# A change to a kernel

A Trainium2 kernel in Tile for eight cores. Each change is traced through the code before it is run; then its result is given, and at the end why.

## The inputs

From the reference program:

~~~python
kernel_name = 'mk_flamingo_gated_d1_seqx_r2_9602ef'
~~~

The reference program's inputs, by name, type and shape, before any split over the cores:

~~~text
x: bfloat16 [4, 1024, 1024]
ctx_1024: bfloat16 [4, 1024, 512]
g_xattn: bfloat16 [1]
g_ffn: bfloat16 [1]
L0_xattn_Wq: bfloat16 [128, 512]
L0_xattn_bq: bfloat16 [128]
L0_xattn_Wk: bfloat16 [128, 512]
L0_xattn_bk: bfloat16 [128]
L0_ffn_W: bfloat16 [1024, 1024]
L0_ffn_b: bfloat16 [1024]
L0_ffn_lora_A: bfloat16 [8, 16, 1024]
L0_ffn_lora_B: bfloat16 [8, 1024, 16]
L0_ffn_gate_w: bfloat16 [8, 1024]
L0_ffn_gate_b: bfloat16 [8]
~~~

## The kernel

This version passes the check below.

~~~python
import concourse.bass as bass
import concourse.tile as tile
from concourse import mybir
from concourse.libnrt import (
    PhysicalAddress,
    get_dma_mask_from_physical,
    logical_to_physical_core_id,
)
from concourse.masks import make_identity
BF = mybir.dt.bfloat16
F32 = mybir.dt.float32
F32R = mybir.dt.float32r
ALU = mybir.AluOpType
ACTF = mybir.ActivationFunctionType
AX = mybir.AxisListType
POOL = mybir.EngineType.Pool
def input_shard_spec():
    bat = ("core_a", "core_b")
    all8 = ("core_a", "core_b", "hbm")
    return {
        "x": (bat, "hbm", None),
        "ctx_1024": (bat, "hbm", None),
        "L0_ffn_W": (all8, None),
        "L0_ffn_lora_A": (all8, None, None),
        "L0_ffn_lora_B": (None, all8, None),
        "L0_ffn_gate_w": (all8, None),
    }
def _bcast(ap, n):
    return ap.rearrange("(o d) -> o d", o=1).to_broadcast([128, n])
def kernel(tc, ins, outs):
    nc = tc.nc
    out = outs[0]
    x, ctx = ins["x"], ins["ctx_1024"]
    FW = 146
    PB = 8 * FW
    PAY = PB + 128
    pieces = [(lt, 512 * j, 512) for lt in range(3) for j in range(2)]
    pieces += [(3, 256 * j, 256) for j in range(4)]
    NP = len(pieces)
    with (
        tc.sbuf_pool(name="const", bufs=1) as cp,
        tc.sbuf_pool(name="work", bufs=2) as wp,
        tc.sbuf_pool(name="small", bufs=4) as sp,
        tc.psum_pool(name="pst", bufs=2) as pst,
    ):
        KT_own = cp.tile([128, 512], F32R, name="KT_own")
        KT_sib = cp.tile([128, 512], F32R, name="KT_sib")
        PT_own = [cp.tile([128, 2, 8, 128], BF, name=f"PT_own{i}") for i in range(2)]
        PT_sib = [cp.tile([128, 2, 8, 128], BF, name=f"PT_sib{i}") for i in range(2)]
        pay = cp.tile([128, PAY], BF, name="pay")
        WT = cp.tile([128, 8, PAY], BF, name="WT")
        ots = [cp.tile([128, pieces[i][2]], BF, name=f"ot{i}") for i in range(NP)]
        recv = [cp.tile([128, 7, pieces[i][2]], BF, name=f"recv{i}") for i in range(NP)]
        nc.scalar.preload_act_table_set("natural_log_exp_and_others")
        ctx_sb = cp.tile([128, 4, 512], BF, name="ctx_sb")
        ctx_v = ctx.rearrange("b (t p) c -> p (b t) c", p=128)
        wqk = cp.tile([128, 2, 512], BF, name="wqk")
        bqk = cp.tile([128, 2], BF, name="bqk")
        gts = cp.tile([128, 2], BF, name="gts")
        x_sb = cp.tile([128, 4, 2, 512], BF, name="x_sb")
        W_sb = cp.tile([128, 1024], BF, name="W_sb")
        ag = cp.tile([17, 1024], BF, name="ag")
        lb = cp.tile([128, 8, 16], BF, name="lb")
        b_sb = cp.tile([128, 1024], BF, name="b_sb")
        gb_sb = cp.tile([128, 8], BF, name="gb_sb")
        ident = cp.tile([128, 128], BF, name="ident")
        warm = cp.tile([128, 512], BF, name="warm")
        eps = cp.tile([128, 1], F32, name="eps")
        iota8 = cp.tile([128, 8], F32, name="iota8")
        bg = cp.tile([128, 1024], F32, name="bg")
        x1 = [cp.tile([128, 1024], F32, name=f"x1_{i}") for i in range(4)]
        wT = cp.tile([128, 2, 4, 128], BF, name="wT")
        cT = cp.tile([128, 2, 4, 256], BF, name="cT")
        QT = cp.tile([128, 512], F32R, name="QT")
        bqf = cp.tile([128, 2], F32, name="bqf")
        th = cp.tile([128, 2], F32, name="th")
        ng1 = cp.tile([128, 1], F32, name="ng1")
        xT = cp.tile([128, 4, 8, 128], BF, name="xT")
        pay_f = pay[:, 0:PB].rearrange("p (q f) -> p q f", q=8)
        nc.scalar.dma_start(wqk[:, 0], ins["L0_xattn_Wk"][:, :])
        for i in range(2):
            nc.sync.dma_start(ctx_sb[:, 2 * i : 2 * i + 2], ctx_v[:, 2 * i : 2 * i + 2])
        nc.scalar.dma_start(wqk[:, 1], ins["L0_xattn_Wq"][:, :])
        make_identity(nc, ident[:])
        with nc.allow_non_contiguous_dma("bias columns"):
            nc.gpsimd.dma_start(bqk[:, 0:1], ins["L0_xattn_bk"].rearrange("(d o) -> d o", o=1))
            nc.gpsimd.dma_start(bqk[:, 1:2], ins["L0_xattn_bq"].rearrange("(d o) -> d o", o=1))
        nc.gpsimd.dma_start(gts[:, 0:1], _bcast(ins["g_xattn"], 1))
        nc.gpsimd.dma_start(gts[:, 1:2], _bcast(ins["g_ffn"], 1))
        nc.sync.dma_start(W_sb[:], ins["L0_ffn_W"][:, :])
        pid_sp = nc.sync.partition_id()
        h_sp = pid_sp % 2
        x_v = x.rearrange("b (t p) c -> p (b t) c", p=128)
        def load_x(eng, h, u):
            for j in range(2):
                off = h * 512 if j == 0 else 512 - h * 512
                eng.dma_start(x_sb[:, 2 * u : 2 * u + 2, j, :], x_v[:, 2 * u : 2 * u + 2, bass.ds(off, 512)])
        load_x(nc.sync, h_sp, 0)
        nc.sync.dma_start(lb[:], ins["L0_ffn_lora_B"].rearrange("e o r -> o e r"))
        nc.sync.dma_start(ag[0:16], ins["L0_ffn_lora_A"].rearrange("e r d -> (e r) d"))
        nc.sync.dma_start(ag[16:17], ins["L0_ffn_gate_w"][:, :])
        nc.vector.memset(warm[:], 0.0)
        nc.vector.memset(eps[:], 1e-5)
        nc.vector.memset(pay_f[:, :, 145:146], 0.0)
        order = {mybir.EngineType.PE, mybir.EngineType.Activation, mybir.EngineType.DVE, POOL, mybir.EngineType.SP}
        with (
            tc.collective(
                replica_groups=[list(range(8))],
                shared_outs=[KT_sib[:], WT[:]] + [t[:] for t in PT_sib] + [t[:] for t in recv],
                sems=5 + NP,
            ) as cc,
            tc.manual_schedule(engines=order),
        ):
            s_w, s_k, s_p0, s_p1, s_l = cc.sems[:5]
            s_out = cc.sems[5:]
            def route(arm, t):
                me = arm.logical % 8
                ph = logical_to_physical_core_id(
                    arm.logical - me + t, arm.node_id_4, trn_type="TRN2"
                )
                pa = PhysicalAddress.from_phys(ph, node_id=arm.node_id_4)
                return pa, get_dma_mask_from_physical(arm.pa.phys, ph)
            def send_sib(dst, src, sem):
                counts = set()
                for arm in tc.SwitchCoreId([POOL]):
                    pa, mask = route(arm, (arm.logical % 8) ^ 1)
                    cc.remote_dma(
                        dst, src, remote_sem=sem, pid=pa.pnc, routing_id=pa.rid, dma_engine_mask=mask
                    )
                    counts.add(mask.bit_count())
                (n,) = counts
                return n
            def send_out(i, src):
                for arm in tc.SwitchCoreId([POOL]):
                    me = arm.logical % 8
                    if me == 0:
                        total = 0
                        for r in range(1, 8):
                            ph = logical_to_physical_core_id(
                                arm.logical + r, arm.node_id_4, trn_type="TRN2"
                            )
                            total += get_dma_mask_from_physical(ph, arm.pa.phys).bit_count()
                        cc.wait_inc(s_out[i], total, acquire=[recv[i][:]])
                    else:
                        pa, mask = route(arm, 0)
                        cc.remote_dma(
                            recv[i][:, me - 1],
                            src,
                            remote_sem=s_out[i],
                            pid=pa.pnc,
                            routing_id=pa.rid,
                            dma_engine_mask=mask,
                            local_sem=s_l,
                        )
                        if i == NP - 1:
                            cc.wait_inc(
                                s_l,
                                NP * mask.bit_count(),
                                acquire_for_writing=[t[:] for t in ots],
                                block_collective=True,
                            )
            h_dve = nc.vector.partition_id() % 2
            h_act = nc.scalar.partition_id() % 2
            def w_t(j, eng):
                pw = pst.tile([128, 4, 128], BF, name="tp")
                for c in range(4):
                    nc.tensor.transpose(pw[:, c], wqk[:, j, c * 128 : (c + 1) * 128], ident[:])
                if eng == 0:
                    nc.vector.tensor_copy(wT[:, j], pw[:])
                else:
                    nc.scalar.copy(wT[:, j], pw[:])
            def c_t(g):
                for h in range(2):
                    pc = pss.tile([128, 2, 2, 128], BF, name="ct")
                    for t in range(2):
                        for c in range(2):
                            cc_ = (2 * h + c) * 128
                            nc.tensor.transpose(pc[:, c, t], ctx_sb[:, 2 * g + t, cc_ : cc_ + 128], ident[:])
                    nc.vector.tensor_copy(cT[:, g, 2 * h : 2 * h + 2], pc[:].rearrange("p c t n -> p c (t n)"))
            def proj(pk, j, src, dst, g, eng):
                for c in range(4):
                    nc.tensor.matmul(pk[:], wT[:, j, c], src(c), start=(c == 0), stop=(c == 3))
                d = dst[:, g * 256 : (g + 1) * 256]
                if eng == 0:
                    nc.vector.tensor_scalar(
                        out=d, in0=pk[:], scalar1=bqf[:, j : j + 1], scalar2=None, op0=ALU.add
                    )
                else:
                    nc.scalar.activation(d, pk[:], ACTF.Identity, bias=bqf[:, j : j + 1], scale=1.0)
            def proj_k(g):
                pk = psm.tile([128, 256], F32, name="mm")
                proj(pk, 0, lambda c: cT[:, g, c], KT_own, g, 1 - g)
            def proj_q(g):
                pk = pst.tile([128, 256], F32, name="tp")
                proj(pk, 1, lambda c: cT[:, g, c], QT, g, g)
            with (
                tc.psum_pool(name="psk", bufs=2, reuse_waits="tile") as psm,
                tc.psum_pool(name="pss", bufs=4, reuse_waits="tile") as pss,
            ):
                wps = psm.tile([128, 512], F32, name="mm")
                for i in range(5):
                    nc.tensor.matmul(wps[:], warm[:, 0:128], warm[:], start=True, stop=True)
                c_t(0)
                w_t(0, 0)
                c_t(1)
                nc.vector.tensor_copy(bqf[:], bqk[:])
                proj_k(0)
                proj_k(1)
                w_t(1, 1)
                n_p = send_sib(KT_sib[:], KT_own[:], s_k)
                proj_q(0)
                proj_q(1)
                nc.scalar.activation(th[:], gts[:], ACTF.Exp, scale=2.0)
                nc.vector.tensor_scalar_add(th[:], th[:], 1.0)
                nc.vector.reciprocal(th[:], th[:])
                nc.vector.tensor_scalar(out=th[:], in0=th[:], scalar1=-2.0, scalar2=1.0, op0=ALU.mult, op1=ALU.add)
                nc.vector.tensor_scalar(out=ng1[:], in0=th[:, 0:1], scalar1=-1.0, scalar2=None, op0=ALU.mult)
                load_x(nc.scalar, h_act, 1)
                cc.wait_inc(s_k, n_p, acquire=[KT_sib[:]])
                nc.gpsimd.dma_start(b_sb[:], _bcast(ins["L0_ffn_b"], 1024))
                nc.gpsimd.dma_start(gb_sb[:], _bcast(ins["L0_ffn_gate_b"], 8))
            def x_t(j, u):
                pt = pst.tile([128, 2, 4, 128], BF, name="tp")
                for t in range(2):
                    for k in range(4):
                        nc.tensor.transpose(
                            pt[:, t, k], x_sb[:, 2 * u + t, j, k * 128 : (k + 1) * 128], ident[:]
                        )
                return pt
            def x_e(j, u, pt, eng):
                dst = xT[:, 2 * u : 2 * u + 2, 4 * j : 4 * j + 4]
                if eng == 0:
                    nc.vector.tensor_copy(dst, pt)
                else:
                    nc.scalar.copy(dst, pt)
            def pay_w():
                pwt = pst.tile([128, 8, 128], BF, name="tp")
                for q in range(8):
                    nc.tensor.transpose(pwt[:, q], W_sb[:, q * 128 : (q + 1) * 128], ident[:])
                return pwt
            def pay_t():
                pt = pst.tile([128, 272], BF, name="tp")
                pag = pt[:, 0:144].rearrange("p (q f) -> p q f", q=8)
                for q in range(8):
                    nc.tensor.transpose(pag[:, q, 0:17], ag[:, q * 128 : (q + 1) * 128], ident[0:17, 0:17])
                nc.tensor.transpose(pt[:, 144:272], lb[:].rearrange("p e r -> p (e r)"), ident[:])
                return pag, pt[:, 144:272]
            def pay_evac(pwt, pag, plb):
                nc.scalar.activation(pay_f[:, :, 0:128], pwt[:], ACTF.Copy, scale=th[:, 1:2])
                nc.scalar.copy(pay_f[:, :, 128:145], pag[:, :, 0:17])
                nc.scalar.activation(pay[:, PB:PAY], plb, ACTF.Copy, scale=th[:, 1:2])
            def pay_send():
                return cc.remote_dma_broadcast_einops(
                    WT[:], pay[:], remote_sem=s_w, repeat="R p f -> S p R f"
                )
            def xm_mm(lt, j, pm, gs=(0, 1)):
                PT = (PT_own, PT_sib)[j]
                for g in gs:
                    for k in range(8):
                        nc.tensor.matmul(
                            pm[:, g * 256 : (g + 1) * 256].rearrange("p (a b) -> p a b", a=2),
                            xT[:, lt, k],
                            PT[g][:, :, (k + 4 * j) % 8],
                            start=(k == 0),
                            stop=(k == 7),
                        )
            xmv, xrs = {}, {}
            def x_mean_act(lt):
                mv = sp.tile([128, 2], F32, name="mva")
                scr = wp.tile([128, 1024], BF, name="x1n")
                nc.scalar.activation(
                    scr[:], x_sb[:, lt].rearrange("p a b -> p (a b)"), ACTF.Copy, scale=-1.0 / 1024,
                    accum_out=mv[:, 1:2],
                )
                xmv[lt] = mv
            def x_var_act(lt):
                mv = xmv[lt]
                ss = sp.tile([128, 1], F32, name="ss")
                scr = wp.tile([128, 1024], BF, name="x1n")
                nc.scalar.activation(
                    scr[:], x_sb[:, lt].rearrange("p a b -> p (a b)"), ACTF.Square, bias=mv[:, 1:2],
                    scale=1.0, accum_out=ss[:],
                )
                rs = sp.tile([128, 1], F32, name="rsa")
                nc.scalar.activation(rs[:], ss[:], ACTF.Ln, bias=eps[:], scale=1.0 / 1024)
                nc.scalar.activation(rs[:], rs[:], ACTF.Exp, scale=-0.5)
                nc.scalar.activation(mv[:, 0:1], mv[:, 1:2], ACTF.Copy, scale=-1.0)
                xrs[lt] = rs
            with tc.psum_pool(name="psb", bufs=3, reuse_waits="tile") as psb:
                pes, nms, Ps, sms, pts = {}, {}, {}, {}, {}
                def e_own(qt):
                    pes[qt] = psb.tile([128, 2, 512], F32, name="big")
                    q0 = QT[:, qt * 128 : (qt + 1) * 128]
                    nc.tensor.matmul(pes[qt][:, 0], q0, KT_own[:], start=True, stop=True)
                def e_sib(qt):
                    q0 = QT[:, qt * 128 : (qt + 1) * 128]
                    nc.tensor.matmul(pes[qt][:, 1], q0, KT_sib[:], start=True, stop=True)
                def mx_own(qt):
                    nms[qt] = sp.tile([128, 2], F32, name="nm")
                    nc.vector.tensor_reduce(
                        out=nms[qt][:, 0:1], in_=pes[qt][:, 0], axis=AX.X, op=ALU.max, negate=True
                    )
                def mx_sib(qt):
                    nc.vector.tensor_reduce(
                        out=nms[qt][:, 1:2], in_=pes[qt][:, 1], axis=AX.X, op=ALU.max, negate=True
                    )
                    nc.vector.tensor_tensor(
                        out=nms[qt][:, 0:1], in0=nms[qt][:, 0:1], in1=nms[qt][:, 1:2], op=ALU.min
                    )
                def mx_all(qt):
                    nms[qt] = sp.tile([128, 2], F32, name="nm")
                    nc.vector.tensor_reduce(
                        out=nms[qt][:, 0:1], in_=pes[qt][:], axis=AX.XY, op=ALU.max, negate=True
                    )
                def exp(qt):
                    P = wp.tile([128, 1024], BF, name="P")
                    sm = sp.tile([128, 1], F32, name="sm")
                    nc.scalar.activation(
                        P[:], pes[qt][:].rearrange("p a b -> p (a b)"), ACTF.Exp, bias=nms[qt][:, 0:1], scale=1.0,
                        accum_out=sm[:],
                    )
                    Ps[qt], sms[qt] = P, sm
                def nrm(qt):
                    sc = sp.tile([128, 1], F32, name="sc")
                    nc.vector.reciprocal(sc[:], sms[qt][:])
                    nc.vector.tensor_scalar(
                        out=Ps[qt][:], in0=Ps[qt][:], scalar1=sc[:], scalar2=th[:, 0:1], op0=ALU.mult, op1=ALU.mult
                    )
                def p_t(qt):
                    pt = pst.tile([128, 8, 128], BF, name="tp")
                    for k in range(8):
                        nc.tensor.transpose(pt[:, k], Ps[qt][:, k * 128 : (k + 1) * 128], ident[:])
                    pts[qt] = pt
                def p_e(qt, eng):
                    dst = PT_own[qt // 2][:, qt % 2]
                    if eng == 0:
                        nc.vector.tensor_copy(dst, pts[qt][:])
                    else:
                        nc.scalar.copy(dst, pts[qt][:])
                e_own(0)
                e_own(1)
                mx_own(0)
                mx_own(1)
                e_own(2)
                x0 = x_t(0, 0)
                x_e(0, 0, x0[:], 1)
                pwt = pay_w()
                plds = pay_t()
                e_sib(0)
                e_sib(1)
                e_sib(2)
                mx_sib(0)
                mx_own(2)
                mx_sib(1)
                pay_evac(pwt, *plds)
                x0 = x_t(1, 0)
                exp(0)
                mx_sib(2)
                exp(1)
                nrm(0)
                p_t(0)
                e_own(3)
                e_sib(3)
                x_e(1, 0, x0[:], 0)
                exp(2)
                nrm(1)
                p_t(1)
                mx_all(3)
                p_e(0, 0)
                xu = psb.tile([128, 2, 2, 4, 128], BF, name="big")
                for j in range(2):
                    for t in range(2):
                        for k in range(4):
                            nc.tensor.transpose(
                                xu[:, j, t, k], x_sb[:, 2 + t, j, k * 128 : (k + 1) * 128], ident[:]
                            )
                exp(3)
                p_e(1, 0)
                send_sib(PT_sib[0][:], PT_own[0][:], s_p0)
                nrm(2)
                p_t(2)
                p_e(2, 1)
                nrm(3)
                p_t(3)
                p_e(3, 0)
                send_sib(PT_sib[1][:], PT_own[1][:], s_p1)
                n_w = pay_send()
                x_mean_act(0)
                x_var_act(0)
                x_e(0, 1, xu[:, 0], 1)
                x_e(1, 1, xu[:, 1], 1)
            nc.gpsimd.iota(
                iota8[:], [[1, 8]], base=0, channel_multiplier=0, allow_small_or_imprecise_dtypes=True
            )
            nc.gpsimd.tensor_scalar(
                out=bg[:], in0=b_sb[:], scalar1=th[:, 1:2], scalar2=0.0, op0=ALU.mult, op1=ALU.add
            )
            cc.wait_inc(s_p0, n_p, acquire=[PT_sib[0][:]])
            cc.wait_inc(s_p1, n_p, acquire=[PT_sib[1][:]])
            cc.wait_inc(s_w, n_w, acquire=[WT[:]])
            def stats(src, tag):
                st = sp.tile([128, 2, 6], F32, name="st" + tag)
                for j in range(2):
                    nc.vector.bn_stats(st[:, j], src[:, 512 * j : 512 * j + 512])
                mv = sp.tile([128, 2], F32, name="mv" + tag)
                nc.vector.bn_aggr(mv[:], st[:].rearrange("p a b -> p (a b)"))
                rs = sp.tile([128, 1], F32, name="rs" + tag)
                nc.scalar.activation(rs[:], mv[:, 1:2], ACTF.Ln, bias=eps[:], scale=1.0)
                nc.scalar.activation(rs[:], rs[:], ACTF.Exp, scale=-0.5)
                return mv, rs
            xnb, st1, x1bs, X1Ts, xgTs = {}, {}, {}, {}, {}
            def x_stats(lt):
                xmv[lt], xrs[lt] = stats(x_sb[:, lt].rearrange("p a b -> p (a b)"), "x")
            def xm_ev(lt, j, pm):
                cols = bass.ds(h_dve * 512 if j == 0 else 512 - h_dve * 512, 512)
                nc.vector.scalar_tensor_tensor(
                    out=x1[lt][:, cols], in0=pm[:], scalar=xrs[lt][:], in1=x_sb[:, lt, j], op0=ALU.mult, op1=ALU.add
                )
                if j == 0:
                    st1[lt] = sp.tile([128, 2, 6], F32, name="st1")
                nc.vector.bn_stats(st1[lt][:, j], x1[lt][:, cols])
            def xm(lt, j):
                pm = psm.tile([128, 512], F32, name="mm")
                xm_mm(lt, j, pm)
                xm_ev(lt, j, pm)
            def ln(lt):
                mv = sp.tile([128, 2], F32, name="mv1")
                nc.vector.bn_aggr(mv[:], st1[lt][:].rearrange("p a b -> p (a b)"))
                rs = sp.tile([128, 1], F32, name="rs1")
                nc.scalar.activation(rs[:], mv[:, 1:2], ACTF.Ln, bias=eps[:], scale=1.0)
                nc.scalar.activation(rs[:], rs[:], ACTF.Exp, scale=-0.5)
                nm = sp.tile([128, 1], F32, name="nm1")
                nc.vector.tensor_scalar(out=nm[:], in0=mv[:, 0:1], scalar1=-1.0, scalar2=None, op0=ALU.mult)
                nc.scalar.activation(nm[:], nm[:], ACTF.Copy, scale=rs[:])
                nb = sp.tile([128, 1], F32, name="nb")
                nc.vector.tensor_scalar(
                    out=nb[:], in0=xmv[lt][:, 0:1], scalar1=xrs[lt][:], scalar2=ng1[:], op0=ALU.mult, op1=ALU.mult
                )
                xnb[lt] = nb
                x1n = wp.tile([128, 1024], BF, name="x1n")
                x1b = cp.tile([128, 1024], F32, name=f"x1b{lt}")
                st1[lt] = (x1n,)
                x1bs[lt] = x1b
                nc.scalar.activation(x1n[:, 0:512], x1[lt][:, 0:512], ACTF.Identity, bias=nm[:], scale=rs[:])
                nc.vector.tensor_scalar(
                    out=x1n[:, 512:1024], in0=x1[lt][:, 512:1024],
                    scalar1=mv[:, 0:1], scalar2=rs[:], op0=ALU.subtract, op1=ALU.mult,
                )
            def addb(lt):
                nc.gpsimd.tensor_tensor(out=x1bs[lt][:], in0=x1[lt][:], in1=bg[:], op=ALU.add)
            def x1_t(lt):
                pt = pst.tile([128, 8, 128], BF, name="tp")
                for k in range(8):
                    nc.tensor.transpose(pt[:, k], st1[lt][0][:, k * 128 : (k + 1) * 128], ident[:])
                X1T = wp.tile([128, 8, 128], BF, name="X1T")
                nc.scalar.copy(X1T[:], pt[:])
                X1Ts[lt] = X1T
            def xa(lt):
                pxa = pso.tile([128, 8, 17], F32, name="pxa", bufs=1)
                for k in range(8):
                    nc.tensor.matmul(
                        pxa[:], X1Ts[lt][:, k], WT[:, :, k * FW + 128 : k * FW + 145], start=(k == 0), stop=(k == 7)
                    )
                lg = sp.tile([128, 8], F32, name="lg")
                nc.vector.tensor_tensor(out=lg[:], in0=pxa[:, :, 16], in1=gb_sb[:], op=ALU.add)
                m8 = sp.tile([128, 8], F32, name="m8")
                i8 = sp.tile([128, 8], mybir.dt.uint32, name="i8")
                nc.vector.max_with_indices(m8[:], i8[:], lg[:])
                i2 = sp.tile([128, 2], F32, name="i2")
                nc.vector.tensor_copy(i2[:], i8[:, 0:2])
                e = sp.tile([128, 1], F32, name="e")
                nc.scalar.activation(e[:], m8[:, 0:1], ACTF.Exp, bias=m8[:, 1:2], scale=-1.0)
                gb = sp.tile([128, 8], F32, name="gb")
                nc.vector.tensor_scalar(
                    out=gb[:], in0=iota8[:], scalar1=i2[:, 1:2], scalar2=e[:], op0=ALU.is_equal, op1=ALU.mult
                )
                ga = sp.tile([128, 8], F32, name="ga")
                nc.vector.scalar_tensor_tensor(
                    out=ga[:], in0=iota8[:], scalar=i2[:, 0:1], in1=gb[:], op0=ALU.is_equal, op1=ALU.add
                )
                den = sp.tile([128, 1], F32, name="den")
                nc.vector.tensor_scalar_add(den[:], e[:], 1.0)
                nc.vector.reciprocal(den[:], den[:])
                xg = sp.tile([128, 8, 16], BF, name="xg")
                nc.vector.scalar_tensor_tensor(
                    out=xg[:], in0=pxa[:, :, 0:16], scalar=den[:],
                    in1=ga[:].unsqueeze(2).to_broadcast([128, 8, 16]), op0=ALU.mult, op1=ALU.mult,
                )
                xgTs[lt] = xg
            def xg_t(lt):
                pg = pst.tile([128, 128], BF, name="tp")
                nc.tensor.transpose(pg[:], xgTs[lt][:].rearrange("p e r -> p (e r)"), ident[:])
                xgT = sp.tile([128, 128], BF, name="xgT")
                nc.vector.tensor_copy(xgT[:], pg[:])
                xgTs[lt] = xgT
            pos = {}
            def w_mm(i, ks=range(8)):
                lt, c0, cw = pieces[i]
                r0, nr = c0 // 128, cw // 128
                if ks[0] == 0:
                    po = pso.tile([128, 512], F32, name="po")
                    pos[i] = (po, po[:, 0:cw].rearrange("p (a b) -> p a b", a=nr))
                for k in ks:
                    nc.tensor.matmul(
                        pos[i][1], X1Ts[lt][:, k], WT[:, r0 : r0 + nr, k * FW : k * FW + 128],
                        start=(k == 0), stop=False,
                    )
            def w_out(i, ev=True):
                lt, c0, cw = pieces[i]
                r0, nr = c0 // 128, cw // 128
                nc.tensor.matmul(pos[i][1], xgTs[lt][:], WT[:, r0 : r0 + nr, PB:PAY], start=False, stop=True)
                if ev:
                    w_ev(i)
            def w_ev(i):
                lt, c0, cw = pieces[i]
                ot = ots[i]
                nc.vector.scalar_tensor_tensor(
                    out=ot[:], in0=pos[i][0][:, 0:cw], scalar=xnb[lt][:], in1=x1bs[lt][:, c0 : c0 + cw],
                    op0=ALU.add, op1=ALU.add,
                )
                send_out(i, ot[:])
                ov = out.rearrange("b (h t p) c -> t p (b h) c", h=2, p=128)[lt]
                cols = slice(c0, c0 + cw)
                nc.sync.dma_start(ov[:, 0, cols], ot[:], cond=(pid_sp == 0))
                nc.sync.dma_start(ov[:, 1:8, cols], recv[i][:], cond=(pid_sp == 0))
            with (
                tc.psum_pool(name="psm", bufs=2, reuse_waits="tile") as psm,
                tc.psum_pool(name="pso", bufs=3, reuse_waits="tile") as pso,
            ):
                x_stats(1)
                xm(0, 0)
                x_mean_act(2)
                x_var_act(2)
                xm(1, 0)
                xm(0, 1)
                ln(0)
                addb(0)
                x_mean_act(3)
                x_var_act(3)
                xm(2, 0)
                xm(1, 1)
                x1_t(0)
                ln(1)
                addb(1)
                pm3 = psm.tile([128, 512], F32, name="mm")
                xm_mm(3, 0, pm3)
                xa(0)
                w_mm(0)
                x1_t(1)
                w_mm(1, range(0, 1))
                xg_t(0)
                w_mm(1, range(1, 3))
                xm_ev(3, 0, pm3)
                w_out(0)
                xm(2, 1)
                ln(2)
                addb(2)
                w_mm(1, range(3, 8))
                w_out(1)
                xa(1)
                w_mm(2)
                x1_t(2)
                w_mm(3, range(0, 1))
                xg_t(1)
                w_mm(3, range(1, 3))
                w_out(2)
                xm(3, 1)
                ln(3)
                addb(3)
                w_mm(3, range(3, 8))
                w_out(3)
                xa(2)
                w_mm(4)
                x1_t(3)
                w_mm(5, range(0, 1))
                xg_t(2)
                w_mm(5, range(1, 3))
                w_out(4)
                w_mm(5, range(3, 8))
                w_out(5)
                xa(3)
                w_mm(6)
                w_mm(7)
                w_mm(8, range(0, 2))
                xg_t(3)
                w_mm(8, range(2, 5))
                w_out(6)
                w_out(7)
                w_mm(8, range(5, 8))
                w_out(8)
                w_mm(9)
                w_out(9)
~~~

## The check

Each version is built for the chip and then run in the instruction-level simulator with its race detector on. The run must end, and the outputs must be finite and agree with the reference within bounds. A version can fail by a data race, a semaphore race, a deadlock, NaN or inf, wrong values, a read of memory that it has not written, or a refusal by the build. The simulator fills memory that was never written with NaN and refuses most reads of bytes that still belong to an earlier tile. Tile gives a tile its slot at its first write; tiles of one tag take their slots in the order in which the code first writes them, while other ready work may be reordered; a deadlock over slots is found when the kernel is built.

## Change 1, to the kernel above

~~~diff
--- before.py
+++ after.py
@@ -84,9 +84,10 @@
         make_identity(nc, ident[:])
         with nc.allow_non_contiguous_dma("bias columns"):
             nc.gpsimd.dma_start(bqk[:, 0:1], ins["L0_xattn_bk"].rearrange("(d o) -> d o", o=1))
-            nc.gpsimd.dma_start(bqk[:, 1:2], ins["L0_xattn_bq"].rearrange("(d o) -> d o", o=1))
         nc.gpsimd.dma_start(gts[:, 0:1], _bcast(ins["g_xattn"], 1))
         nc.gpsimd.dma_start(gts[:, 1:2], _bcast(ins["g_ffn"], 1))
+        with nc.allow_non_contiguous_dma("bias columns"):
+            nc.gpsimd.dma_start(bqk[:, 1:2], ins["L0_xattn_bq"].rearrange("(d o) -> d o", o=1))
         nc.sync.dma_start(W_sb[:], ins["L0_ffn_W"][:, :])
         pid_sp = nc.sync.partition_id()
         h_sp = pid_sp % 2
@@ -189,10 +190,22 @@
                     nc.scalar.activation(d, pk[:], ACTF.Identity, bias=bqf[:, j : j + 1], scale=1.0)
             def proj_k(g):
                 pk = psm.tile([128, 256], F32, name="mm")
-                proj(pk, 0, lambda c: cT[:, g, c], KT_own, g, 1 - g)
+                proj(pk, 0, lambda c: cT[:, g, c], KT_own, g, 0)
             def proj_q(g):
-                pk = pst.tile([128, 256], F32, name="tp")
+                pk = psm.tile([128, 256], F32, name="mm")
                 proj(pk, 1, lambda c: cT[:, g, c], QT, g, g)
+            def pay_w():
+                pwt = pst.tile([128, 8, 128], BF, name="tp")
+                for q in range(8):
+                    nc.tensor.transpose(pwt[:, q], W_sb[:, q * 128 : (q + 1) * 128], ident[:])
+                return pwt
+            def pay_t():
+                pt = pst.tile([128, 272], BF, name="tp")
+                pag = pt[:, 0:144].rearrange("p (q f) -> p q f", q=8)
+                for q in range(8):
+                    nc.tensor.transpose(pag[:, q, 0:17], ag[:, q * 128 : (q + 1) * 128], ident[0:17, 0:17])
+                nc.tensor.transpose(pt[:, 144:272], lb[:].rearrange("p e r -> p (e r)"), ident[:])
+                return pag, pt[:, 144:272]
             with (
                 tc.psum_pool(name="psk", bufs=2, reuse_waits="tile") as psm,
                 tc.psum_pool(name="pss", bufs=4, reuse_waits="tile") as pss,
@@ -203,18 +216,19 @@
                 c_t(0)
                 w_t(0, 0)
                 c_t(1)
-                nc.vector.tensor_copy(bqf[:], bqk[:])
+                nc.vector.tensor_copy(bqf[:, 0:1], bqk[:, 0:1])
                 proj_k(0)
+                w_t(1, 1)
                 proj_k(1)
-                w_t(1, 1)
                 n_p = send_sib(KT_sib[:], KT_own[:], s_k)
-                proj_q(0)
-                proj_q(1)
+                pwt = pay_w()
                 nc.scalar.activation(th[:], gts[:], ACTF.Exp, scale=2.0)
                 nc.vector.tensor_scalar_add(th[:], th[:], 1.0)
                 nc.vector.reciprocal(th[:], th[:])
                 nc.vector.tensor_scalar(out=th[:], in0=th[:], scalar1=-2.0, scalar2=1.0, op0=ALU.mult, op1=ALU.add)
-                nc.vector.tensor_scalar(out=ng1[:], in0=th[:, 0:1], scalar1=-1.0, scalar2=None, op0=ALU.mult)
+                nc.vector.tensor_copy(bqf[:, 1:2], bqk[:, 1:2])
+                proj_q(0)
+                proj_q(1)
                 load_x(nc.scalar, h_act, 1)
                 cc.wait_inc(s_k, n_p, acquire=[KT_sib[:]])
                 nc.gpsimd.dma_start(b_sb[:], _bcast(ins["L0_ffn_b"], 1024))
@@ -233,20 +247,9 @@
                     nc.vector.tensor_copy(dst, pt)
                 else:
                     nc.scalar.copy(dst, pt)
-            def pay_w():
-                pwt = pst.tile([128, 8, 128], BF, name="tp")
-                for q in range(8):
-                    nc.tensor.transpose(pwt[:, q], W_sb[:, q * 128 : (q + 1) * 128], ident[:])
-                return pwt
-            def pay_t():
-                pt = pst.tile([128, 272], BF, name="tp")
-                pag = pt[:, 0:144].rearrange("p (q f) -> p q f", q=8)
-                for q in range(8):
-                    nc.tensor.transpose(pag[:, q, 0:17], ag[:, q * 128 : (q + 1) * 128], ident[0:17, 0:17])
-                nc.tensor.transpose(pt[:, 144:272], lb[:].rearrange("p e r -> p (e r)"), ident[:])
-                return pag, pt[:, 144:272]
-            def pay_evac(pwt, pag, plb):
+            def pay_evac_w(pwt):
                 nc.scalar.activation(pay_f[:, :, 0:128], pwt[:], ACTF.Copy, scale=th[:, 1:2])
+            def pay_evac_t(pag, plb):
                 nc.scalar.copy(pay_f[:, :, 128:145], pag[:, :, 0:17])
                 nc.scalar.activation(pay[:, PB:PAY], plb, ACTF.Copy, scale=th[:, 1:2])
             def pay_send():
@@ -304,6 +307,7 @@
                     nc.vector.tensor_reduce(
                         out=nms[qt][:, 1:2], in_=pes[qt][:, 1], axis=AX.X, op=ALU.max, negate=True
                     )
+                def comb(qt):
                     nc.vector.tensor_tensor(
                         out=nms[qt][:, 0:1], in0=nms[qt][:, 0:1], in1=nms[qt][:, 1:2], op=ALU.min
                     )
@@ -322,10 +326,10 @@
                     Ps[qt], sms[qt] = P, sm
                 def nrm(qt):
                     sc = sp.tile([128, 1], F32, name="sc")
-                    nc.vector.reciprocal(sc[:], sms[qt][:])
-                    nc.vector.tensor_scalar(
-                        out=Ps[qt][:], in0=Ps[qt][:], scalar1=sc[:], scalar2=th[:, 0:1], op0=ALU.mult, op1=ALU.mult
-                    )
+                    nc.gpsimd.tensor_scalar(
+                        out=sc[:], in0=th[:, 0:1], scalar1=sms[qt][:], scalar2=None, op0=ALU.divide
+                    )
+                    nc.vector.tensor_scalar(out=Ps[qt][:], in0=Ps[qt][:], scalar1=sc[:], scalar2=None, op0=ALU.mult)
                 def p_t(qt):
                     pt = pst.tile([128, 8, 128], BF, name="tp")
                     for k in range(8):
@@ -340,33 +344,36 @@
                 e_own(0)
                 e_own(1)
                 mx_own(0)
+                e_own(2)
                 mx_own(1)
-                e_own(2)
                 x0 = x_t(0, 0)
+                plds = pay_t()
+                pay_evac_w(pwt)
                 x_e(0, 0, x0[:], 1)
-                pwt = pay_w()
-                plds = pay_t()
+                pay_evac_t(*plds)
                 e_sib(0)
                 e_sib(1)
                 e_sib(2)
                 mx_sib(0)
                 mx_own(2)
+                comb(0)
                 mx_sib(1)
-                pay_evac(pwt, *plds)
-                x0 = x_t(1, 0)
                 exp(0)
                 mx_sib(2)
+                comb(1)
+                comb(2)
                 exp(1)
                 nrm(0)
-                p_t(0)
                 e_own(3)
                 e_sib(3)
-                x_e(1, 0, x0[:], 0)
+                p_t(0)
+                mx_all(3)
                 exp(2)
+                p_e(0, 0)
                 nrm(1)
                 p_t(1)
-                mx_all(3)
-                p_e(0, 0)
+                exp(3)
+                p_e(1, 0)
                 xu = psb.tile([128, 2, 2, 4, 128], BF, name="big")
                 for j in range(2):
                     for t in range(2):
@@ -374,17 +381,21 @@
                             nc.tensor.transpose(
                                 xu[:, j, t, k], x_sb[:, 2 + t, j, k * 128 : (k + 1) * 128], ident[:]
                             )
-                exp(3)
-                p_e(1, 0)
-                send_sib(PT_sib[0][:], PT_own[0][:], s_p0)
                 nrm(2)
                 p_t(2)
+                x10 = psb.tile([128, 2, 2, 4, 128], BF, name="big")
+                for t in range(2):
+                    for k in range(4):
+                        nc.tensor.transpose(x10[:, 0, t, k], x_sb[:, t, 1, k * 128 : (k + 1) * 128], ident[:])
                 p_e(2, 1)
                 nrm(3)
+                send_sib(PT_sib[0][:], PT_own[0][:], s_p0)
                 p_t(3)
                 p_e(3, 0)
+                x_e(1, 0, x10[:, 0], 0)
                 send_sib(PT_sib[1][:], PT_own[1][:], s_p1)
                 n_w = pay_send()
+                nc.vector.tensor_scalar(out=ng1[:], in0=th[:, 0:1], scalar1=-1.0, scalar2=None, op0=ALU.mult)
                 x_mean_act(0)
                 x_var_act(0)
                 x_e(0, 1, xu[:, 0], 1)
~~~

### Trace

1. Hunks in order.
   - The `bqk[:, 1:2]` load moves behind the two `gts` loads on the gpsimd queue.
   - `proj_k` evacuates both groups on VectorE. `proj_q` takes its PSUM from `psm` tag `mm` instead of `pst` tag `tp`.
   - `pay_w` and `pay_t` are defined earlier. `bqf` is copied one column at a time. `w_t(1, 1)` goes between the two `proj_k`. `pay_w()` and the `th` chain go before `proj_q`. The `ng1` write moves far down.
   - `pay_evac` is split in two, and `comb` is split from `mx_sib`.
   - `nrm` computes `sc` on gpsimd as th/sm.
   - The attention sequence is reordered. `x_t(1, 0)` becomes `x10` in `psb` tag `big`. `send_sib` of `PT_own[0]` moves after `nrm(3)`.

2. Bias columns. Does any projection read a column of `bqf` before its write? `tensor_copy(bqf[:, 0:1], bqk[:, 0:1])` precedes `proj_k(0)`, which reads `bqf[:, 0:1]`. `tensor_copy(bqf[:, 1:2], bqk[:, 1:2])` precedes both `proj_q`, which read `bqf[:, 1:2]`. Each source column has its own DMA, and Tile puts the wait on it. Both columns are covered.

3. Moved names. `pay_w` uses `pst`, `W_sb` and `ident`, all bound before it; `pay_t` adds `ag` and `lb`, also bound. `proj_q` looks up `psm` when called, inside the `psk` block, so it finds the first pool. The later `psm` binding comes after the last `proj_q`.

4. Tag `mm` in `psk`, two one-bank slots: `wps`, pk0, pk1, pq0, pq1. `wps` has no reader and frees after its five matmuls. pk1 needs `wps` gone. pq0 needs pk0 evacuated (VectorE). pq1 needs pk1 evacuated (VectorE, traced earlier). Banks: 2 + 4 + 2 = 8. `psb` later takes 3 x 2 = 6, and with `pst` that is 8 again. The `big` tiles that land on pq banks wait for those evacuations, and `e_own` reads `QT` in any case, so this forms no cycle.

5. Tag `tp`, two slots. First writes in order: w_t0, w_t1, pwt, x0, plds, p_t0, p_t1, p_t2, p_t3.
   - pwt needs the `wT[:, 0]` copy. x0 needs the `wT[:, 1]` copy on ScalarE. Both are traced earlier.
   - plds is first written by `plds = pay_t()`, while pwt and x0 are both still held; their readers `pay_evac_w(pwt)` and `x_e(0, 0, x0[:], 1)` come later in the code. Is this a slot deadlock? TensorE stops at plds. ScalarE reaches `pay_evac_w` after `th` Exp, the `proj_q(1)` evacuation and `load_x`. Its inputs are pwt, written by TensorE long before, and `th`, finished by VectorE before the `proj_q(0)` evacuation. Nothing there waits on a TensorE instruction at or behind plds. pwt is released, plds gets the slot, and `pay_evac_t` follows. The inversion costs a stall and makes no cycle.
   - p_t0 takes x0's slot after `x_e`. p_t1 takes plds's after `pay_evac_t`. p_t2 needs `p_e(0, 0)`, and p_t3 needs `p_e(1, 0)`.

6. Tag `big`, three slots: pes0, pes1, pes2, pes3, xu, x10. pes3 needs `exp(0)` done, xu needs `exp(1)`, x10 needs `exp(2)`. Tag `P` has two: `exp(2)` needs `p_t(0)` to have read P0, and `exp(3)` needs `p_t(1)`.

7. Does the engine order close a loop over those slots?
   - TensorE: e_own(3), e_sib(3), p_t0, p_t1, xu, p_t2, x10, p_t3.
   - ScalarE: exp0, exp1, exp2, exp3, p_e(2).
   - VectorE: comb0, mx_sib(1), mx_sib(2), comb1, comb2, nrm0, mx_all(3), p_e(0), nrm1, p_e(1), nrm2, nrm3, p_e(3), x_e(1, 0).
   - exp0 follows comb0. e_own(3) follows exp0. nrm0 needs exp0 and lets p_t0 run; exp2 follows p_t0. mx_all(3) needs only e_own(3) and e_sib(3). nrm1 needs exp1, then p_t1, then exp3 and p_e(1). p_t2 needs exp2 and p_e(0). x10 needs exp2. p_t3 needs nrm3, hence exp3, and p_e(1).
   - Every edge points backwards in time, so the chain drains.

8. Max statistics. `comb(0)` follows mx_own(0) and mx_sib(0). `comb(1)` and `comb(2)` follow their own mx_own and mx_sib. `exp(0)`, `exp(1)` and `exp(2)` each follow their `comb`. `mx_all(3)` precedes `exp(3)`. `nms[2]` is created by `mx_own(2)` before `mx_sib(2)` uses it. Nothing goes unmerged.

9. New `nrm`. The old scale was P * (1/sm) * th0; the new one is P * (th0/sm), with in0 = `th[:, 0:1]` divided by `sms`. The value is equal up to rounding, and sm is positive because the maximum contributes 1. Legality: gpsimd operands are [128, 1] fp32 in SBUF, and PSUM is not touched. The Trainium skill does not say which ALU operations gpsimd takes, so a divide there rests on no printed rule; gpsimd `tensor_scalar` with a column scalar is already used for `bg`.
   Engine crossing: ScalarE writes `sms`, gpsimd writes `sc`, VectorE reads `sc`; Tile places these waits. `sc` has four buffers for four tiles.

10. gpsimd order: KT send, wait on `s_k`, two loads, nrm0 to nrm3, send p0, send p1, broadcast, then the waits. Could a core block here and starve its sibling? The `s_k` wait needs only the sibling's KT send, which precedes the sibling's own wait. The divides need local exps, which need `KT_sib`. Both siblings send p0 and p1 before either waits on them. The semaphore counts `n_p` and `n_w` are untouched.

11. `x10` holds 2*2*4*128 bf16 = 4 KiB, and only `x10[:, 0]` is written. Is the unwritten half read? `x_e(1, 0, x10[:, 0], 0)` reads [128, 2, 4, 128] into `xT[:, 0:2, 4:8]` of the same shape. The source `x_sb[:, t, 1, ...]` matches what `x_t(1, 0)` read. The other half stays unread.

12. `xT` columns 4 to 7 are first read in `xm(0, 0)`, behind that copy. `ng1` is written before `x_mean_act(0)` and first read in `ln(0)`. `pay_evac_w` and `pay_evac_t` together fill `pay` columns as before, ahead of `pay_send`; column 145 keeps its memset. PSUM banks: VectorE reads of pes bank 0 and TensorE writes of bank 1 are different banks, and pwt, x0 and plds are never live in one bank together.

13. Weighing: no cycle, unwritten read, lost wait or changed value was found. The riskiest new access is plds's slot, closed by `pay_evac_w(pwt)`, whose inputs all come earlier. The residual risk is the gpsimd divide at build. The forecast is that the version should pass.

Verdict before the run: it passes the check (chance of passing: 82 in 100).

### Result

The version was refused by the build.

~~~text
AssertionError: tensor_scalar on nc.gpsimd: op0=divide and op1=bypass must each be one of bypass, add, subtract, mult, max, min, is_equal, is_gt, is_ge, is_le, is_lt, the Pool engine's TENSOR_SCALAR op set (neuron-cc: NCC_IXCG966 "Instruction engine check failed (Pool)"; a bit-vector op pair is a Vector-engine-only form there, NCC_IBIR766). not_equal and the bit-vector ops run on nc.vector.tensor_scalar; divide, pow, mod and abs_max on neither engine's tensor_scalar
~~~

## Trying a fix

Steps 9 and 13 left this open: the message's `op0=divide` on `nc.gpsimd` is the `sc` instruction in `nrm`. Neither engine's `tensor_scalar` divides, so the repair needs `nc.vector.reciprocal` and a gpsimd `mult`. The other gpsimd `tensor_scalar`, for `bg`, uses only `mult` and `add`; `op1=bypass` is allowed.

~~~diff
--- before.py
+++ after.py
@@ -327,6 +327,7 @@
                 def nrm(qt):
                     sc = sp.tile([128, 1], F32, name="sc")
+                    nc.vector.reciprocal(sc[:], sms[qt][:])
                     nc.gpsimd.tensor_scalar(
-                        out=sc[:], in0=th[:, 0:1], scalar1=sms[qt][:], scalar2=None, op0=ALU.divide
+                        out=sc[:], in0=sc[:], scalar1=th[:, 0:1], scalar2=None, op0=ALU.mult
                     )
                     nc.vector.tensor_scalar(out=Ps[qt][:], in0=Ps[qt][:], scalar1=sc[:], scalar2=None, op0=ALU.mult)
~~~

Both operations are legal, and `sc` still holds th/sm up to rounding, with the small product on gpsimd and one scalar in the wide multiply. The new crossing runs VectorE, gpsimd, VectorE within one `nrm`; the gpsimd step needs only the reciprocal before it, so no cycle arises. `sc` keeps four buffers. The refusal may have hidden a later fault, most likely over the slot of `plds`, whose predecessors' readers stand later in the code. A pass is likelier. Chance of passing: 80 in 100.

The patched version passed the check.

The run confirms that the build accepts the new pair in `nrm` and that the outputs agree with the reference; the patched version was not run on a chip. The patch cures the fault. It gives up having VectorE free of the reciprocal, and adds one instruction per `nrm`. The forecast's "needs only the reciprocal before it" is false: the gpsimd step also reads `th[:, 0:1]`, written long before. Nor does the repair need a gpsimd `mult`: the kernel before the change makes both multiplications in one `nc.vector.tensor_scalar`, which the build accepts. No other place needs mending.

## Why change 1 failed

An instruction passes the build only if every ALU operation in it belongs to the set that its engine accepts for that instruction. The rule and the set come from the message. The assertion tests only the operations of the call, so no schedule, slot or semaphore plays a part, and moving the same call to `nc.vector` would not have helped. Before the change these lines were protected because the quotient was built from a VectorE reciprocal and two multiplications.

On a chip. The build refuses this version, so no program exists and nothing reaches a chip.

The trace in hindsight. Step 9 went wrong. It reached the line and named no rule that allows the divide, then offered as support that "gpsimd `tensor_scalar` with a column scalar is already used for `bg`". That call shows the instruction and its operand form accepted with `mult` and `add`; it says nothing of a division. The printed code gave a warning: it contains no other `ALU.divide`, and in the kernel before the change each division, for `th`, `sc` and `den`, goes through `nc.vector.reciprocal`. Step 13 named the divide only as a residual risk and called the slot of `plds` the riskiest access; the patched version passed with that slot order unchanged.

Step 10 is also wrong in its premise. It places `cc.wait_inc(s_k, ...)` in the gpsimd order as a wait, and likewise the calls on `s_p0`, `s_p1` and `s_w` at its end. Without `block_collective=True` such a call only declares a count and holds no engine; the count on `s_k` holds this core's later accesses of `KT_sib`, such as the reads in `e_sib`. Its conclusion of no starvation is unaffected.

To carry over. When a change moves arithmetic to another engine or gives an instruction a new ALU operation, check that operation against the set the engine accepts for that instruction. An existing call with other operations proves only those operations.
